# A change to a kernel

A Trainium2 kernel in raw Bass. Each change is traced through the code before it is run; then its result is given, and at the end why.

## The inputs

From the reference program:

~~~python
kernel_name = 'mk_decoder_postln_d1_seqx_r4_e4b050'
~~~

The reference program's inputs, by name, type and shape:

~~~text
x: float32 [16, 128, 256]
ctx_1024: float32 [16, 128, 256]
L0_attn_Wq: float32 [256, 1024]
L0_attn_Wkv: float32 [256, 2048]
L0_attn_Wo: float32 [1024, 256]
L0_attn_bo: float32 [256]
L0_xattn_igate_kernel: float32 [768, 4]
L0_xattn_igate_bias: float32 [4]
L0_xattn_fgate_kernel: float32 [768, 4]
L0_xattn_fgate_bias: float32 [4]
L0_xattn_rms_scale: float32 [64]
L0_ffn_gamma: float32 [256]
L0_ffn_beta: float32 [256]
L0_ffn_Wr: float32 [256, 8]
L0_ffn_br: float32 [8]
L0_ffn_W1: float32 [8, 256, 1024]
L0_ffn_b1: float32 [8, 1024]
L0_ffn_W2: float32 [8, 1024, 256]
L0_ffn_b2: float32 [8, 256]
~~~

## The kernel

This version passes the check below. Parts that the changes do not touch are left out, as marked.

~~~python
from contextlib import ExitStack
import concourse.bass as bass
from concourse import mybir
F32 = mybir.dt.float32
F32R = mybir.dt.float32r
I32 = mybir.dt.int32
U32 = mybir.dt.uint32
ALU = mybir.AluOpType
ACT = mybir.ActivationFunctionType
AX = mybir.AxisListType
P = 128
LN_EPS = 1e-5
MLSTM_EPS = 1e-6
RMS_EPS = 1e-6
class Chain:
    def __init__(self, eng, sem):
        self.eng, self.sem, self.base, self.k = eng, sem, 0, 0
    def start(self, base):
        self.base, self.k = base, 0
    def link(self, ins):
        self.k += 1
        ins.then_inc(self.sem, 1)
        self.eng.wait_ge(self.sem, self.base + self.k)
def decoder_layer(nc, x, ctx, wq, wkv, wo, bo, ig_w, ig_b, fg_w, fg_b, rms, gamma, beta,
                  wr, br, w1, b1, w2, b2, out):
    B, S, D = x.shape
    INNER = wq.shape[1]
    HD = 64
    NH = INNER // HD
    KC = D // P
    PAIRS = B // 2
    STEPS = 4
    IC = INNER // P
    SCALE = float(HD) ** -0.5
    XH = ig_w.shape[1]
    E, _, F = w1.shape
    FC = F // P
    QUADS = B // 4
    N_TILES = (2 * B * S + E + E * (P - 1)) // P
    MAX_E_TILES = B * S // P + 1
    REGION = MAX_E_TILES * P
    N_ROWS = (E + 1) * REGION
    assert S == P and D == 2 * P and NH == 16 and XH == 4 and XH * HD == D and N_TILES % 2 == 0
    es = ExitStack()
    with es:
        def sb(name, shape, dt=F32):
            return es.enter_context(nc.sbuf_tensor(name, shape, dt))
        def sem(name):
            return es.enter_context(nc.semaphore(name))
# ... lines 50 to 52 left out
        def over(area, base, name, words):
            return nc.alloc_sbuf_tensor_at(name, [P, words], F32R, offset=base + area)
        W_WORDS = KC * F + FC * D
        arena_at = nc.sbuf_base
        arena = sb("arena", [P, 4 * W_WORDS])
        RING = 3
        DEPTH = 4
# ... lines 60 to 88 left out
        def carve(area, n):
            v = area[:, off[0]:off[0] + n]
            off[0] += n
            return v
# ... lines 93 to 114 left out
        AUG = P + 2
# ... lines 116 to 121 left out
        BH = B * XH
# ... lines 123 to 152 left out
        GR = 36
# ... lines 154 to 207 left out
        wgtT = [over(0, at, f"wgtT{g}", 4 * S)[0:3 * E, :]
                for g, at in enumerate((ctx_aug_at, ctx_aug_at + 16 * S, xnT_at, x1T_at))]
        wgt3 = xT2[0][:, :, :].rearrange("p c t -> p (c t)")[:, 0:3 * B * E].rearrange("p (b k e) -> p b k e", b=B, k=3)
        gmax_dram = nc.dram_tensor("gmax_dram", [PAIRS, XH, 2 * S], F32, kind="Internal").ap()
        xg_dram = nc.dram_tensor("xg_dram", [N_ROWS, D], F32, kind="Internal").ap()
        y_dram = nc.dram_tensor("y_dram", [N_TILES * P, D], F32, kind="Internal").ap()
        negmx = sb("negmx", [P, 2, 8])
        rsum = sb("rsum", [P, 2, 8])
        rinv = sb("rinv", [P, 2, 8])
        stats = sb("stats", [P, 2, 6])
        mv = sb("mv", [P, 2, 2])
        ve = sb("ve", [P, 2])
        rstd = sb("rstd", [P, 2])
        banks = es.enter_context(nc.psum_tensor("bank", [P, 8 * 512], F32))
        bank = [banks[:, 512 * i:512 * (i + 1)] for i in range(8)]
        ps_ring = [*bank[0:6], bank[7]]
        ps_score = banks[:, 2 * 512:4 * 512]
        ps_pT = banks[:, 4 * 512:6 * 512]
        ps_oT = bank[6]
        ps_wo = bank[7]
        ident_ready = sem("ident_ready")
        x_loaded = sem("x_loaded")
        xs_loaded = sem("xs_loaded")
        wqkv_loaded = [[sem(f"w{kind}{half}_loaded") for kind in "qkv"] for half in range(2)]
        attn_rounded = sem("attn_rounded")
        attn_split = sem("attn_split")
        wo_rounded = sem("wo_rounded")
        wo_split = sem("wo_split")
        x_rounded = sem("x_rounded")
        wo_loaded = sem("wo_loaded")
        bo_loaded = sem("bo_loaded")
        proj_done = sem("proj_done")
        ring_free = [sem(f"ring_free{k}") for k in range(7)]
        scores_done = sem("scores_done")
        max_ready = sem("max_ready")
        exp_done = sem("exp_done")
        pT_done = sem("pT_done")
        pT_copied = sem("pT_copied")
        probs_ready = sem("probs_ready")
        oT_done = sem("oT_done")
        oT_rounded = sem("oT_rounded")
        oT_split = sem("oT_split")
        wo_done = sem("wo_done")
        wo_read = sem("wo_read")
        var_ready = sem("var_ready")
        rstd_ready = sem("rstd_ready")
        x1_ready = sem("x1_ready")
        dve_step = sem("dve_step")
        stats_seen = sem("stats_seen")
        stored = sem("stored")
        zeros_ready = sem("zeros_ready")
        zeros_stored = sem("zeros_stored")
        out_cleared = sem("out_cleared")
        aug_ready = sem("aug_ready")
        ctx_loaded = [sem(f"ctx_loaded{k}") for k in range(2)]
        gw_cleared = sem("gw_cleared")
        small_loaded = sem("small_loaded")
        gws_ready = sem("gws_ready")
        rms_ready = sem("rms_ready")
        gates_read = sem("gates_read")
        abs_done = sem("abs_done")
        expf_done = sem("expf_done")
        lnf_done = sem("lnf_done")
        gmax_ready = sem("gmax_ready")
        gmax_stored = sem("gmax_stored")
        m_ready = sem("m_ready")
        em_ready = sem("em_ready")
        mrep_loaded = [sem(f"mrep_loaded{k}") for k in range(2)]
        decay_done = sem("decay_done")
        masked = sem("masked")
        pool_seen = sem("pool_seen")
        gamma_loaded = sem("gamma_loaded")
        sumsq_ready = sem("sumsq_ready")
        rsq_ready = sem("rsq_ready")
        var2_ready = sem("var2_ready")
        rstd2_ready = sem("rstd2_ready")
        var4_ready = sem("var4_ready")
        rstd4_ready = sem("rstd4_ready")
        xn_ready = sem("xn_ready")
        xn_normed = sem("xn_normed")
        xn_scaled = sem("xn_scaled")
        tot_ready = sem("tot_ready")
        route_exp_in = sem("route_exp_in")
        route_exp_out = sem("route_exp_out")
        counts_in = sem("counts_in")
        slot_ready = sem("slot_ready")
        route_ready = sem("route_ready")
        scattered_early = sem("scattered_early")
        scattered_late = sem("scattered_late")
        early_known = sem("early_known")
        sp_seen = sem("sp_seen")
        w_loaded = [sem(f"w{k + 1}_loaded") for k in range(2)]
        b1_loaded = sem("b1_loaded")
        w_rounded = sem("w_rounded")
        w_split = sem("w_split")
        xgT_rounded = sem("xgT_rounded")
        xgT_split = sem("xgT_split")
        hidT_rounded = sem("hidT_rounded")
        hidT_split = sem("hidT_split")
        xgT_done = sem("xgT_done")
        hid_done = sem("hid_done")
        hid_biased = sem("hid_biased")
        hidT_done = sem("hidT_done")
        y_done = sem("y_done")
        y_rows_ready = sem("y_rows_ready")
        low_gathered = [sem(f"low_gathered{k}") for k in range(4)]
        low_weighed = sem("low_weighed")
        high_added = sem("high_added")
        own_added = sem("own_added")
        low_added = sem("low_added")
        input_doubled = sem("input_doubled")
        y_copied = sem("y_copied")
        z_gathered = sem("z_gathered")
        b2_loaded = sem("b2_loaded")
        c_ready = sem("c_ready")
        csum_done = sem("csum_done")
        dterm_ready = sem("dterm_ready")
        wgtT_done = sem("wgtT_done")
        wgt_rounded = sem("wgt_rounded")
        diag_ready = sem("diag_ready")
        wgt_split = sem("wgt_split")
        wgtT_copied = sem("wgtT_copied")
        part_done = sem("part_done")
        out_ready = sem("out_ready")
        out_scaled = sem("out_scaled")
        consts_ready = sem("consts_ready")
        tri_ready = sem("tri_ready")
        xg_loaded = [sem(f"xg_loaded{k}") for k in range(DEPTH)]
        y_stored = [sem(f"y_stored{k}") for k in range(DEPTH)]
        gathered = [sem(f"gathered{k}") for k in range(PAIRS)]
        shift_ready = sem("shift_ready")
        ZERO_ROWS = N_ROWS // P // (E + 1)
        LOOPED = N_TILES - 12
        BY_POOL = range(0, B, 2)
        assert LOOPED % DEPTH == 0
        def fillers(i, s):
            def of(kind, p, *a):
                return [(kind, p, *a)] if 0 <= p < PAIRS else []
            if s == 0:
                first = [("q", 0, 2), ("k", 0, 2)] if i == 0 else []
                return (first + of("q", i, 3) + of("w", i - 1, 1, 0) + of("w", i - 1, 1, 1),
                        of("k", i, 3) + of("C", i - 1) + of("N", i - 3))
            if s == 1:
                return (of("T", i - 2) + of("L", i - 3) + of("X", i - 1) + of("x", i + 1) + of("v", i, 1, 0),
                        of("v", i, 0, 1) + of("G", i - 1) + of("v", i, 1, 1))
            if s == 2:
                return (of("U", i - 2, 0) + of("q", i + 1, 0) + of("U", i - 2, 1) + of("k", i + 1, 0),
                        of("q", i + 1, 1) + of("k", i + 1, 1) + of("R", i - 3))
            return (of("v", i + 1, 0, 0) + of("S", i - 1) + of("q", i + 1, 2) + of("w", i, 0, 0),
                    of("k", i + 1, 2) + of("w", i, 0, 1))
        A, Y, Z = PAIRS - 3, PAIRS - 2, PAIRS - 1
        DRAIN = [("w", Z, 1, 0), ("C", Z), ("w", Z, 1, 1), ("T", Y), ("X", Z), ("U", Y, 0), ("G", Z), ("U", Y, 1), ("N", A),
                 ("L", A), ("B", Z), ("S", Z), ("T", Z), ("R", A), ("U", Z, 0), ("U", Z, 1), ("N", Y), ("L", Y), ("N", Z),
                 ("L", Z), ("R", Y), ("R", Z)]
        def u_of(p):
            return u2[p == Z]
        def step(s):
            return s // 2, s % 2
        FIRST = [("x", 0), ("q", 0, 0), ("k", 0, 0), ("q", 0, 1), ("k", 0, 1), ("v", 0, 0, 0)]
        ordinal, place, uses = {}, {}, [0] * 7
        for at_end, units in ((False, FIRST + [un for i in range(PAIRS) for s in range(STEPS) for part in fillers(i, s)
                                               for un in part]), (True, DRAIN)):
            turn = 0
            for un in units:
                if un[0] != "w":
                    ordinal[un] = len(ordinal)
                    if not at_end and un[0] in "TLRG":
                        ks = (4, 5) if un[0] == "T" else (6,)
                    else:
                        ks = [(turn + k) % (6 if at_end else 2) for k in range(2 if un[0] in "TB" else 1)]
                        turn += len(ks)
                    place[un] = [(k, uses[k]) for k in ks]
                    for k in ks:
                        uses[k] += 1
        def ring(un):
            return [ps_ring[k] for k, _ in place[un]]
        def done(eng, un):
            eng.wait_ge(proj_done, ordinal[un] + 1)
        def read(eng, un):
            for k, n in place[un]:
                eng.wait_ge(ring_free[k], n + 1)
        EARLY, LATE = 16 * (4 * Z - 1), 16 * 5
        def all_scattered(eng):
            eng.wait_ge(scattered_early, EARLY)
            eng.wait_ge(scattered_late, LATE)
        def bank_of(p):
            return bank[(3, 4, 5, 6, 0, 1, 7, 2)[p]]
        def added(b):
            return bank_of(b // 2)[:, D:2 * D] if b % 2 else y_all[:, 0, b, :]
        block = es.enter_context(nc.Block())
        @block.sync
        def _(sp):
            sp.dma_start(xs[:, :, :], x[0:2].rearrange("b s d -> s b d")).then_inc(xs_loaded, 16)
            wq_v = wq.rearrange("(c p) n -> p c n", p=P)
            wkv_v = wkv.rearrange("(c p) n -> p c n", p=P)
            for half in range(2):
                n = slice(half * 512, (half + 1) * 512)
                for k, (raw, w) in enumerate(((wq_raw, wq_v), (wk_raw, wkv_v[:, :, 0:INNER]), (wv_raw, wkv_v[:, :, INNER:]))):
                    sp.dma_start(raw[:, :, n], w[:, :, n]).then_inc(wqkv_loaded[half][k], 16)
            sp.dma_start(wo_raw, wo.rearrange("(c p) n -> p c n", p=P)).then_inc(wo_loaded, 16)
            sp.dma_start(bo_rep[:, :], bo[None, :].broadcast_to([P, D])).then_inc(bo_loaded, 16)
            sp.dma_start(xres[:, :, :], x.rearrange("b s d -> s b d")).then_inc(x_loaded, 16)
            for k in range(2):
                for b in range(2):
                    sp.dma_start(ctx_aug[:, k, b, :, 1:P + 1], ctx[2 * k + b].rearrange("s (c e) -> s c e", c=KC))\
                        .then_inc(ctx_loaded[k], 16)
            sp.wait_ge(gw_cleared, 1)
            for w, b, r, to in ((ig_w, ig_b, 0, ib), (fg_w, fg_b, 32, fb)):
                sp.dma_start(gw[:, :, r:r + XH], w.rearrange("(c p) n -> p c n", p=P)).then_inc(small_loaded, 16)
                sp.dma_start(to[:, :], b[:, None]).then_inc(small_loaded, 16)
            sp.dma_start(wr_sb[:, :, :], wr.rearrange("(c p) n -> p c n", p=P)).then_inc(small_loaded, 16)
            sp.dma_start(br_rep[:, :], br[None, :].broadcast_to([P, E])).then_inc(small_loaded, 16)
            sp.dma_start(rms_rep[:, :], rms[None, :].broadcast_to([P, HD])).then_inc(small_loaded, 16)
            sp.dma_start(gamma_rep, gamma[None, :].broadcast_to([P, D])).then_inc(gamma_loaded, 16)
            sp.dma_start(beta_rep, beta[None, :].broadcast_to([P, D])).then_inc(gamma_loaded, 16)
            done(sp, ("x", 0))
            sp.dma_start(xs[:, :, :], x[2:4].rearrange("b s d -> s b d")).then_inc(xs_loaded, 16)
            sp.wait_ge(zeros_ready, 1)
            def clear_rows(k):
                sp.dma_start(xg_dram.rearrange("(p r) d -> p r d", p=P)[:, k * ZERO_ROWS:(k + 1) * ZERO_ROWS, :],
                             zeros[:, :].unsqueeze(1).broadcast_to([P, ZERO_ROWS, D])).then_inc(zeros_stored, 16)
            def clear_out(k):
                n = N_TILES // 2
                sp.dma_start(y_dram.rearrange("(p r) d -> p r d", p=P)[:, k * n:(k + 1) * n, :],
                             zeros[:, :].unsqueeze(1).broadcast_to([P, n, D])).then_inc(out_cleared, 16)
            def spread_maxima(p):
                sp.wait_ge(gmax_ready, p + 1)
                sp.dma_start(gmax_dram[p], gmax).then_inc(gmax_stored, 16)
                sp.wait_ge(gmax_stored, 16 * (p + 1))
                if p > 0:
                    done(sp, ("U", p - 1, 1))
                for b in range(2):
                    sp.dma_start(dec[:, b, :, :],
                                 gmax_dram[p:p + 1, :, b * S:(b + 1) * S].broadcast_to([P, XH, S]))\
                        .then_inc(mrep_loaded[b], 16)
            for i in range(PAIRS):
                for s in range(STEPS):
                    if s == 1 and i + 2 < PAIRS:
                        done(sp, ("x", i + 1))
# ... lines 447 to 462 left out
            def row_of(j):
                at = sp.value_load(tile_row[0:1, bass.ds(j, 1)], min_val=0, max_val=N_ROWS - P)
                return bass.ds(at, P)
# ... lines 466 to 477 left out
            def slots(j, z, more):
                if more:
                    rows = row_of(j + DEPTH)
                    sp.wait_ge(xgT_done, j + 1)
                    sp.dma_start(xg[z], xg_dram[rows, :]).then_inc(xg_loaded[z], 16)
                sp.wait_ge(y_copied, j + 1)
                sp.dma_start(y_dram[bass.ds(j * P, P), :], ysb[z]).then_inc(y_stored[z], 16)
# ... lines 485 to 497 left out
        def _(pool):
# ... lines 499 to 522 left out
            def load_raw(e, part):
                if part == 0:
                    pool.dma_start(w_raw[:, 0:KC * F].rearrange("p (c f) -> p c f", c=KC),
                                   w1[e].rearrange("(c p) f -> p c f", p=P)).then_inc(w_loaded[0], 16)
                else:
                    pool.dma_start(w_raw[:, KC * F:].rearrange("p (c n) -> p c n", c=FC),
                                   w2[e].rearrange("(c p) n -> p c n", p=P)).then_inc(w_loaded[1], 16)
            def load_bias(e):
                if e > 0:
                    pool.wait_ge(b1_loaded, 16 * e)
                pool.dma_start(b1_rep[:, e % RING, :], b1[e:e + 1, :].broadcast_to([P, F])).then_inc(b1_loaded, 16)
            def load_after_first(part):
                pool.wait_ge(w_split, part + 1)
                load_raw(1, part)
# ... lines 537 to 558 left out
            def rstd_of_pair(p):
                pool.wait_ge(var_ready, p + 1)
                pool.tensor_tensor(rstd[:, :], ve[:, :], neghalf[:, 0:2], ALU.pow).then_inc(rstd_ready, 1)
            def mask(p, b):
                pool.wait_ge(decay_done, 2 * p + b + 1)
                pool.affine_select(out=dec[:, b, :, :], in_=dec[:, b, :, :], compare_op=ALU.is_ge, fill=0.0, base=0,
                                   pattern=[[0, XH], [1, S]], channel_multiplier=-1).then_inc(masked, 1)
            def head_norm(p):
                pool.wait_ge(sumsq_ready, p + 1)
                pool.tensor_tensor(rsq[:, :], ssq[:, :], neghalf[:, 0:8], ALU.pow).then_inc(rsq_ready, 1)
            def both_norms(p):
                pool.wait_ge(var2_ready, p + 1)
                pool.tensor_tensor(rstd2[:, :], var2[:, :], neghalf[:, 0:4], ALU.pow).then_inc(rstd2_ready, 1)
            def scale_xn(p):
                xn2 = xn_all[:, 2 * p:2 * p + 2, :]
                pool.wait_ge(xn_normed, p + 1)
                pool.tensor_tensor(xn2, xn2, gamma_rep.unsqueeze(1).broadcast_to([P, 2, D]), ALU.mult)\
                    .then_inc(xn_scaled, 1)
                pool.wait_ge(xn_scaled, p + 1)
                pool.tensor_tensor(xn2, xn2, beta_rep.unsqueeze(1).broadcast_to([P, 2, D]), ALU.add)\
                    .then_inc(xn_ready, 1)
            def rstd_of(n):
                pool.wait_ge(var4_ready, n + 1)
                pool.tensor_tensor(rstd4[n % 2][:, :], ve4[n % 2][:, :], neghalf[:, 0:4], ALU.pow).then_inc(rstd4_ready, 1)
            def scatter(p):
                if p == 0:
                    pool.wait_ge(zeros_stored, 16 * (E + 1))
                pool.wait_ge(slot_ready, p + 1)
                if p == Z:
                    pool.wait_ge(scattered_late, 16)
                    pool.sem_inc(pool_seen, 1)
                for b in range(2 * p, 2 * p + 2):
                    for k in range(2):
                        pool.indirect_dma_start(xg_dram, bass.IndirectOffsetOnAxis(ap=slot[:, k, b:b + 1], axis=0),
                                                xn_all[:, b, :], None)\
                            .then_inc(scattered_late if p == Z or (p, b, k) == (A, 2 * A + 1, 1) else scattered_early, 16)
            assert PAIRS == E
            pool.wait_ge(gamma_loaded, 32)
            for i in range(PAIRS):
                for s in range(STEPS):
                    if s == 0 and i >= 2:
                        mask(i - 2, 0)
                    if s == 0 and i >= 3:
                        scale_xn(i - 3)
                    if s == 0 and i >= 2:
                        mask(i - 2, 1)
                    if s == 0 and i >= 1:
                        rstd_of_pair(i - 1)
                    if (i, s) == (Z, 2):
                        done(pool, ("v", Z, 1, 1))
                        for part in range(2):
                            load_raw(0, part)
                    if s == 2 and i >= 2:
                        head_norm(i - 2)
                    if s == 3 and i >= 3:
                        scatter(i - 3)
                    if s == 3 and i >= 2:
                        both_norms(i - 2)
            for b in range(2):
                mask(Y, b)
            rstd_of_pair(Z)
            scale_xn(A)
            load_bias(0)
            load_bias(1)
            load_after_first(0)
            head_norm(Y)
            load_after_first(1)
            for b in range(2):
                mask(Z, b)
            scatter(A)
            both_norms(Y)
            head_norm(Z)
            scale_xn(Y)
            both_norms(Z)
            load_bias(2)
            scatter(Y)
            scatter(Z)
            for k in range(2):
                pool.tensor_copy(wgt3[:, :, k, :], wgt[:, :, :]).then_inc(wgt_rounded, 1)
            pool.wait_ge(wgt_rounded, 2)
            pool.tensor_tensor(wgt3[:, :, 2, :], wgt[:, :, :], wgt3[:, :, 0, :].bitcast(F32), ALU.subtract)\
                .then_inc(wgt_split, 1)
            pool.wait_ge(y_rows_ready, 1)
            for part in range(2):
                rest_of_second(part)
            for part in range(2):
                split(2, part)
            pool.wait_ge(route_ready, 1)
            stores = []
            for e in range(RING, E):
                if e == E - 1:
                    stores = [pool.value_load(stored_by[0:1, at:at + 1], min_val=16, max_val=16 * (N_TILES // DEPTH + 1))
                              for at in range(4 * DEPTH)]
                pool.wait_ge(y_done, pool.value_load(tile_end[0:1, e - RING:e - RING + 1], min_val=1, max_val=N_TILES))
                pool.sem_inc(pool_seen, 1)
                load_bias(e)
                for part in range(2):
                    split(e, part)
                if e == E - 3:
                    pool.tensor_tensor(xres[:, :, :], xres[:, :, :], xres[:, :, :], ALU.add).then_inc(input_doubled, 1)
            for p in range(PAIRS):
                pool.tensor_tensor(diag[:, p, :], ident[:, :], share[:, 1, 2 * p + 1:2 * p + 2].broadcast_to([P, P]), ALU.mult)\
                    .then_inc(diag_ready, 1)
            pool.wait_ge(w_split, 2 * E)
            for k in range(3):
                pool.dma_start(b2_sb[k * E:(k + 1) * E, :], b2).then_inc(b2_loaded, 16)
            def rows_stored(h, k):
                for z in range(DEPTH):
                    pool.wait_ge(y_stored[z], stores[(2 * h + k) * DEPTH + z])
                    pool.sem_inc(pool_seen, 1)
            def gather(k, b, landed):
                pool.indirect_dma_start(y_all[:, k, b, :], None, y_dram,
                                        bass.IndirectOffsetOnAxis(ap=y_row[:, k, b:b + 1], axis=0)).then_inc(landed, 16)
            def add_low(b):
                low = y_all[:, 0, b, :]
                pool.wait_ge(low_gathered[b % 4], 16 * (b // 4 + 1))
                pool.tensor_tensor(low, low, share[:, 0, b:b + 1].broadcast_to([P, D]), ALU.mult).then_inc(low_weighed, 1)
                pool.wait_ge(low_weighed, b // 2 + 1)
                pool.tensor_tensor(low, low, xres[:, b, :], ALU.add).then_inc(low_added, 1)
            pool.wait_ge(input_doubled, 1)
            for b in range(B):
                if b % 8 == 0:
                    rows_stored(b // 8, 0)
                gather(0, b, low_gathered[b % 4])
                if b - 2 in BY_POOL:
                    add_low(b - 2)
            add_low(B - 2)
            for b in range(B):
                if b % 8 == 0:
                    rows_stored(b // 8, 1)
                if b == 0:
                    pool.indirect_dma_start(yz, None, y_dram, bass.IndirectOffsetOnAxis(ap=zslot[:, 0:1], axis=0))\
                        .then_inc(z_gathered, 16)
                gather(1, b, gathered[b // 2])
            for q in range(QUADS):
                rstd_of(q)
            for z in range(DEPTH):
                pool.wait_ge(y_stored[z], 16 * (N_TILES // DEPTH + 1))
        @block.tensor
        def _(pe):
            def three(out, l_hi, l_lo, r_hi, r_lo, start, stop):
                pe.matmul(out, l_hi, r_hi, start=start, stop=False)
                pe.matmul(out, l_hi, r_lo, start=False, stop=False)
                return pe.matmul(out, l_lo, r_hi, start=False, stop=stop)
            def unit(un):
                kind, p, *a = un
                dst = ring(un)[0]
                if kind == "x":
                    pe.wait_ge(xs_loaded, 16 * (p + 1))
                    for c in range(KC):
                        for b in range(2):
                            last = pe.transpose(dst[:, (2 * c + b) * P:(2 * c + b + 1) * P], xs[:, b, c * P:(c + 1) * P],
                                                ident[:, :])
                elif kind in "qk":
                    g, = a
                    if g == 0:
                        read(pe, ("x", p))
                    if p == 0 and g % 2 == 0:
                        pe.wait_ge(attn_split, 3 * (g // 2) + "qk".index(kind) + 1)
                    hi, lo = (wq_hi, wq_lo) if kind == "q" else (wkv_hi, wkv_lo)
                    for j in range(2):
                        n = slice((2 * g + j) * P, (2 * g + j + 1) * P)
                        for c in range(KC):
                            last = three(dst[:, j * 2 * S:(j + 1) * 2 * S], hi[:, c, n], lo[:, c, n],
                                         xT_hi[p % 2][:, c, :], xT_lo[p % 2][:, c, :], c == 0, c == KC - 1)
                elif kind == "v":
                    b, half = a
                    if p == 0:
                        pe.wait_ge(attn_split, 3 * half + 3)
                    t, n = slice(b * S, (b + 1) * S), slice(INNER + half * 512, INNER + (half + 1) * 512)
                    for c in range(KC):
                        last = three(dst[:, :], xT_hi[p % 2][:, c, t], xT_lo[p % 2][:, c, t], wkv_hi[:, c, n], wkv_lo[:, c, n],
                                     c == 0, c == KC - 1)
                elif kind in "XC":
                    if kind == "X":
                        pe.wait_ge(x1_ready, p + 1)
                    else:
                        pe.wait_ge(ctx_loaded[p % 2], 32 * (p // 2 + 1))
                    for c in range(KC):
                        for b in range(2):
                            src = xres[:, 2 * p + b, c * P:(c + 1) * P] if kind == "X" else \
                                ctx_aug[:, p % 2, b, c, 1:P + 1]
                            last = pe.transpose(dst[:, (2 * c + b) * P:(2 * c + b + 1) * P], src, ident[:, :])
                elif kind == "G":
                    pe.wait_ge(gws_ready, 1)
                    if p < Z:
                        pe.wait_ge(wo_read, 2 * (p + 1))
                    read(pe, ("X", p))
                    read(pe, ("C", p))
                    for c in range(KC):
                        pe.matmul(dst[0:GR, 0:2 * S], gw[:, c, :], x1T[p % 2][:, c, :], start=c == 0, stop=False)
                    for c in range(KC):
                        last = pe.matmul(dst[0:GR, 0:2 * S], gws[:, c, :], ctxT[p % 2][:, c, :], start=False,
                                         stop=c == KC - 1)
                elif kind == "S":
                    pe.wait_ge(em_ready, p + 1)
                    for k, rows in enumerate((gdiff, cum)):
                        for b in range(2):
                            at = (2 * k + b) * XH
                            last = pe.transpose(dst[:, at:at + XH], rows[:, b * S:(b + 1) * S], ident[0:XH, 0:XH])
                elif kind == "T":
                    if p < Y:
                        pe.wait_ge(pT_copied, STEPS * (p + 2) + 1)
                    for c in range(KC):
                        for b in range(2):
                            for odd in range(2):
                                r = HD * odd
                                last = pe.matmul(ring(un)[odd][:, (2 * b + c) * S:(2 * b + c + 1) * S],
                                                 ctxT[p % 2][r:r + HD, c, b * S:(b + 1) * S],
                                                 x1T[p % 2][r:r + HD, c, b * S:(b + 1) * S], start=True, stop=True)
                elif kind == "B":
                    pe.wait_ge(gmax_ready, p + 1)
                    for h in range(XH):
                        at = h % 2 * 2 * S
                        last = pe.matmul(ring(un)[h // 2][:, at:at + 2 * S], ident[0:XH, h:h + 1].broadcast_to([XH, P]),
                                         gmax, start=True, stop=True)
                elif kind == "U":
                    b, = a
                    pe.wait_ge(aug_ready, 2)
                    read(pe, ("T", p))
                    for h in range(XH):
                        c, at = h // 2, h % 2 * (HD + 1)
                        last = pe.matmul(dst[:, c * AUG + at:c * AUG + at + HD + 1], dec[:, b, h, :],
                                         ctx_aug[:, p % 2, b, c, at:at + HD + 1], start=True, stop=True)
                elif kind == "N":
                    pe.wait_ge(xn_ready, p + 1)
                    for c in range(KC):
                        for b in range(2):
                            last = pe.transpose(dst[:, (2 * c + b) * P:(2 * c + b + 1) * P],
                                                xn_all[:, 2 * p + b, c * P:(c + 1) * P], ident[:, :])
                elif kind == "L":
                    read(pe, ("N", p))
# ... lines 791 to 869 left out
            def fill(n):
                for _ in range(n):
                    pe.matmul(bank[6][:, 0:P], ident[:, :], ident[:, :], start=True, stop=True)
# ... lines 873 to 894 left out
            def slot_transposes(j, z):
                pe.wait_ge(xg_loaded[z], 4 * (j - z) + 16)
                for c in range(KC):
                    last = pe.transpose(bank[0][:, c * P:(c + 1) * P], xg[z][:, c * P:(c + 1) * P], ident[:, :])
                last.then_inc(xgT_done, 1)
# ... lines 900 to 914 left out
            def hidden_transposes(j, par):
                for half in range(2):
                    pe.wait_ge(hid_biased, 2 * j + half + 1)
                    for c in range(4):
                        f = (4 * half + c) * P
                        last = pe.transpose(bank[3 + half][:, c * P:(c + 1) * P], hid[par][:, f:f + P], ident[:, :])
                    last.then_inc(hidT_done, 1)
            def expert_of(j):
                return pe.value_load(tile_e[0:1, bass.ds(j, 1)], min_val=0, max_val=E - 1)
# ... lines 924 to 940 left out
            def tile(j, z, ahead, e, e_next, look):
                par = z % 2
                if ahead >= 1:
                    hidden(j + 1, 1 - par, 0, e_next)
                hidden_transposes(j, par)
                if ahead >= 1:
                    hidden(j + 1, 1 - par, 1, e_next)
                if ahead >= 2:
                    pe.wait_ge(xgT_split, j + 2)
                    slot_transposes(j + 2, (z + 2) % DEPTH)
                return expert_out(j, par, e, look)
            def shares_transposed(g):
                if g > 0:
                    pe.wait_ge(wgtT_copied, g)
                for b in range(4):
                    last = pe.transpose(bank[7][0:3 * E, b * S:(b + 1) * S],
                                        wgt3[:, 4 * g + b, :, :].rearrange("p k e -> p (k e)").bitcast(F32), ident[:, :])
                last.then_inc(wgtT_done, 1)
# ... lines 959 to 977 left out
            BODY = 8
            LAST = (N_TILES - 2) // BODY * BODY
# ... lines 980 to 988 left out
            def low_in(p):
                pe.wait_ge(low_added, min(p + 1, len(BY_POOL)))
                pe.wait_ge(own_added, 2 * p + 2 - min(p + 1, len(BY_POOL)))
                pe.matmul(bank_of(p)[:, 0:2 * D], ident[:, :], y_all[:, 0, 2 * p:2 * p + 2, :].rearrange("p b n -> p (b n)"),
                          start=True, stop=False)
            def constants_in(p):
                for b in (2 * p, 2 * p + 1):
                    pe.matmul(bank_of(p)[:, b % 2 * D:(b % 2 + 1) * D], wgtT[b // 4][:, b % 4 * S:(b % 4 + 1) * S], c3,
                              start=False, stop=False)
            def high_in(p):
                pe.wait_ge(diag_ready, p + 1)
                pe.wait_ge(gathered[p], 16 * 2)
                pe.matmul(bank_of(p)[:, D:2 * D], diag[:, p, :], y_all[:, 1, 2 * p + 1, :], start=False, stop=True)\
                    .then_inc(part_done, 1)
# ... lines 1003 to 1049 left out
            def copies(part):
                for un in part:
                    copy_unit(un)
# ... lines 1053 to 1061 left out
            def soft_gates(p):
                act.wait_ge(gates_read, p + 1)
                nc.scalar.activation(softp, gmax, ACT.Abs, bias=fb[:, 0:1]).then_inc(abs_done, 1)
                act.wait_ge(abs_done, p + 1)
                nc.scalar.activation(softp, softp, ACT.Exp, scale=-1.0).then_inc(expf_done, 1)
                act.wait_ge(expf_done, p + 1)
                nc.scalar.activation(softp, softp, ACT.Ln, bias=1.0).then_inc(lnf_done, 1)
            def exp_of_m(p):
                act.wait_ge(m_ready, p + 1)
                nc.scalar.activation(cum, cum, ACT.Exp, scale=-1.0).then_inc(em_ready, 1)
            def choice_exp(p):
                act.wait_ge(route_exp_in, p + 1)
                nc.scalar.activation(ex, logit, ACT.Exp).then_inc(route_exp_out, 1)
# ... lines 1075 to 1087 left out
            def round_early(e, part):
                n = (512, D)[part]
                both = w_ring[:, e, part * W_WORDS:(part + 1) * W_WORDS].rearrange("p (g k n) -> p g k n", k=2, n=n)
                act.wait_ge(w_loaded[part], 16 * e + 16)
                nc.scalar.copy(both[:, :, 0, :], w_raw[:, part * KC * F:(part + 1) * KC * F]
                               .rearrange("p (g n) -> p g n", n=n)).then_inc(w_rounded, 1)
# ... lines 1094 to 1149 left out
            act.sem_inc(ring_free[place[("B", Z)][0][0]], 1)
            act.sem_inc(ring_free[place[("B", Z)][1][0]], 1)
# ... lines 1152 to 1160 left out
            def round_xg(j, par):
                act.wait_ge(xgT_done, j + 1)
                nc.scalar.copy(xgT_hi[:, par, :, :], bank[0][:, 0:KC * P].rearrange("p (c t) -> p c t", c=KC))\
                    .then_inc(xgT_rounded, 1)
            def relu(j, par):
                for half in range(2):
                    act.wait_ge(hidT_done, 2 * j + half + 1)
                    nc.scalar.activation(hidT_hi[:, par, 4 * half:4 * half + 4, :],
                                         bank[3 + half][:, :].rearrange("p (c t) -> p c t", c=4), ACT.Relu)\
                        .then_inc(hidT_rounded, 1)
            def copy_shares(g):
                act.wait_ge(wgtT_done, g + 1)
                nc.scalar.copy(wgtT[g], bank[7][0:3 * E, :]).then_inc(wgtT_copied, 1)
# ... lines 1174 to 1197 left out
        def _(dve):
            chain = Chain(dve, dve_step)
            chain.start(0)
            def maxima(n):
                dve.wait_ge(scores_done, n + 1)
                nc.vector.tensor_reduce(negmx[:, n % 2, :], ps_score.rearrange("p (h t) -> p h t", h=8), AX.X, ALU.max,
                                        negate=True).then_inc(max_ready, 1)
            def weights_of(n):
                dve.wait_ge(exp_done, n + 1)
                chain.link(nc.vector.reciprocal(rinv[:, n % 2, :], rsum[:, n % 2, :]))
                p = probs[:, n % 2, :].rearrange("p (h t) -> p h t", h=8)
                nc.vector.tensor_tensor(p, p, rinv[:, n % 2, :].unsqueeze(2).broadcast_to([P, 8, S]), ALU.mult)\
                    .then_inc(probs_ready, 1)
            def rest_x(p):
                dve.wait_ge(x_rounded, p + 1)
                un = ("x", p)
                dve.tensor_tensor(xT_lo[p % 2][:, :, :], ring(un)[0].rearrange("p (c t) -> p c t", c=KC),
                                  xT_hi[p % 2][:, :, :].bitcast(F32), ALU.subtract).then_inc(ring_free[place[un][0][0]], 1)
            def rest_o(n):
                half, b = step(n % STEPS)
                dve.wait_ge(oT_rounded, n + 1)
                hi, lo = (t[:, b, 4 * half:4 * half + 4, :] for t in (oT_hi, oT_lo))
                dve.tensor_tensor(lo, ps_oT.rearrange("p (c t) -> p c t", c=4), hi.bitcast(F32), ALU.subtract)\
                    .then_inc(oT_split, 1)
            def read_wo(i, b):
                dve.wait_ge(wo_done, 2 * i + b + 1)
                nc.vector.tensor_tensor(yln[:, b, :], ps_wo[:, 0:D], bo_rep[:, :], ALU.add).then_inc(wo_read, 1)
# ... lines 1225 to 1236 left out
            def normalise(i):
                dve.wait_ge(rstd_ready, i + 1)
                for b in range(2):
                    last = nc.vector.tensor_scalar(xres[:, 2 * i + b, :], yln[:, b, :], mv[:, b, 0:1],
                                                   rstd[:, b:b + 1], ALU.subtract, ALU.mult)
                last.then_inc(x1_ready, 1)
# ... lines 1243 to 1327 left out
            def over_e(v):
                return v.unsqueeze(2).broadcast_to([P, 2, E])
            def over_b(v):
                return v.unsqueeze(1).broadcast_to([P, 2, E])
# ... lines 1332 to 1339 left out
            def first_choice(p):
                dve.wait_ge(route_exp_out, p + 1)
                dve.tensor_reduce(tot, ex, AX.X, ALU.add).then_inc(tot_ready, 1)
                pick(p, 0)
                dve.wait_ge(tot_ready, p + 1)
                chain.link(dve.scalar_tensor_tensor(ex, hot[:, 0, :, :], -2.0, ex, ALU.mult, ALU.add))
            def pick(p, k):
                pair = slice(2 * p, 2 * p + 2)
                chain.link(dve.tensor_reduce(best[:, k, :], ex, AX.X, ALU.max))
                chain.link(dve.tensor_tensor(is_top, ex, over_e(best[:, k, :]), ALU.is_equal))
                chain.link(dve.tensor_tensor(is_top, is_top, over_b(em8[:, :]), ALU.mult))
                chain.link(dve.tensor_reduce(idx[:, k, pair], is_top, AX.X, ALU.min))
                chain.link(dve.tensor_tensor(hot[:, k, :, :], over_b(em8[:, :]), over_e(idx[:, k, pair]), ALU.is_equal))
# ... lines 1353 to 1365 left out
            def choose(p):
                first_choice(p)
                second_choice(p)
# ... lines 1369 to 1380 left out
            def rest_early(e, part):
                n = (512, D)[part]
                both = w_ring[:, e, part * W_WORDS:(part + 1) * W_WORDS].rearrange("p (g k n) -> p g k n", k=2, n=n)
                dve.wait_ge(w_rounded, 2 * e + part + 1)
                dve.tensor_tensor(both[:, :, 1, :], w_raw[:, part * KC * F:(part + 1) * KC * F]
                                  .rearrange("p (g n) -> p g n", n=n), both[:, :, 0, :].bitcast(F32), ALU.subtract)\
                    .then_inc(w_split, 1)
# ... lines 1388 to 1483 left out
            def bias(j, par, e, half):
                dve.wait_ge(hid_done, 2 * j + half + 1)
                dve.tensor_tensor(hid[par][:, half * 512:(half + 1) * 512], bank[1 + half][:, :],
                                  b1_rep[:, e % RING, half * 512:(half + 1) * 512], ALU.add).then_inc(hid_biased, 1)
            def rows_out(j, z):
                dve.wait_ge(y_done, j + 1)
                dve.wait_ge(y_stored[z], 4 * (j - z) + 16)
                dve.tensor_reduce(ysb[z], bank[5 + z % 2][:, :].rearrange("p (k n) -> p n k", k=2), AX.X, ALU.add)\
                    .then_inc(y_copied, 1)
            def expert_of(j):
                return dve.value_load(tile_e[0:1, bass.ds(j, 1)], min_val=0, max_val=E - 1)
            def rest_xg(j, par):
                dve.wait_ge(xgT_rounded, j + 1)
                dve.tensor_tensor(xgT_lo[:, par, :, :], bank[0][:, 0:KC * P].rearrange("p (c t) -> p c t", c=KC),
                                  xgT_hi[:, par, :, :].bitcast(F32), ALU.subtract).then_inc(xgT_split, 1)
            def rest_hidden(j, par):
                for half in range(2):
                    dve.wait_ge(hidT_rounded, 2 * j + half + 1)
                    hi = hidT_hi[:, par, 4 * half:4 * half + 4, :].rearrange("p c t -> p (c t)")
                    lo = hidT_lo[:, par, 4 * half:4 * half + 4, :].rearrange("p c t -> p (c t)")
                    dve.scalar_tensor_tensor(lo, bank[3 + half][:, :], 0.0, hi.bitcast(F32), ALU.max, ALU.subtract)\
                        .then_inc(hidT_split, 1)
            def tile(j, z, ahead):
                par = z % 2
                if ahead >= 1:
                    e = expert_of(j + 1)
                    bias(j + 1, 1 - par, e, 0)
                rest_hidden(j, par)
                if ahead >= 1:
                    bias(j + 1, 1 - par, e, 1)
                if ahead >= 2:
                    rest_xg(j + 2, par)
                rows_out(j, z)
            w_cnt = wide[:, 0:E * MAX_E_TILES].rearrange("p (e j) -> p e j", e=E)
            chain.link(dve.tensor_tensor(w_cnt, n1[:, 0:E].unsqueeze(2).broadcast_to([P, E, MAX_E_TILES]),
                                         iorow[:, 0:MAX_E_TILES].unsqueeze(1).broadcast_to([P, E, MAX_E_TILES]),
                                         ALU.is_gt))
            chain.link(dve.tensor_reduce(tiles_e, w_cnt, AX.X, ALU.add))
            chain.link(dve.tensor_tensor_scan(ends, tiles_e, tiles_e, 0.0, ALU.add, ALU.max))
            w_tile = wide.rearrange("p (j e) -> p j e", e=E)
            chain.link(dve.tensor_tensor(w_tile, ends.unsqueeze(1).broadcast_to([P, N_TILES, E]),
                                         iotile[:, :].unsqueeze(2).broadcast_to([P, N_TILES, E]), ALU.is_le))
            chain.link(dve.tensor_reduce(tile_f, w_tile, AX.X, ALU.add))
            chain.link(dve.tensor_scalar(tile_e[:, :], tile_f, float(E - 1), None, ALU.min))
            chain.link(dve.tensor_copy(tile_end[:, :], ends))
            chain.link(dve.tensor_scalar(apart, tiles_e, -float(P), float(REGION), ALU.mult, ALU.add))
            chain.link(dve.tensor_tensor(w_tile, w_tile, apart.unsqueeze(1).broadcast_to([P, N_TILES, E]), ALU.mult))
            chain.link(dve.tensor_reduce(first_f, w_tile, AX.X, ALU.add))
            chain.link(dve.tensor_tensor(first_f, first_f, iorow[:, :], ALU.add))
            chain.link(dve.tensor_tensor(y_first[:, :], ends, tiles_e, ALU.subtract))
            dve.tensor_copy(tile_row[:, :], first_f).then_inc(route_ready, 1)
            def rows_of_y():
                chain.link(dve.tensor_scalar(y_first[:, :], y_first[:, :], float(P), None, ALU.mult))
                chain.link(dve.tensor_tensor(own[:, :], y_first[0:3 * E, :], of_row[:, :], ALU.mult))
                chain.link(dve.tensor_reduce(zslot_f[:, :], own[:, :], AX.X, ALU.add))
                chain.link(dve.tensor_copy(zslot[:, :], zslot_f[:, :]))
                chain.link(dve.tensor_tensor(shift[:, :], y_first[:, :], first_row[:, :], ALU.subtract))
                chain.link(dve.tensor_scalar(shift[:, :], shift[:, :], 1.0, None, ALU.add))
                which = idx[:, :, :].rearrange("p k b -> p (k b)")
                wide_of = [P, 2 * B, E]
                chain.link(dve.tensor_tensor(of_idx, em8[:, :].unsqueeze(1).broadcast_to(wide_of),
                                             which.unsqueeze(2).broadcast_to(wide_of), ALU.is_equal))
                chain.link(dve.tensor_tensor(of_idx, of_idx, shift[:, :].unsqueeze(1).broadcast_to(wide_of), ALU.mult))
                chain.link(dve.tensor_reduce(own_row[:, :], of_idx, AX.X, ALU.add))
                chain.link(dve.tensor_tensor(own_row[:, :], own_row[:, :], row_f[:, :, :].rearrange("p k b -> p (k b)"),
                                             ALU.add))
            def shares_of_y():
                both = own_row[:, :].rearrange("p (k b) -> p k b", k=2)
                for k, op in ((0, ALU.min), (1, ALU.max)):
                    dve.tensor_tensor(y_row[:, k, :], both[:, 0, :], both[:, 1, :], op)
                    last = dve.tensor_tensor(part_of[:, k, :], both[:, k, :], both[:, 1 - k, :], ALU.is_lt)
                chain.link(last)
                chain.link(dve.tensor_tensor(part_of[:, :, :], part_of[:, :, :], score[:, :, :], ALU.mult))
                chain.link(dve.tensor_tensor(share[:, 0, :], part_of[:, 0, :], part_of[:, 1, :], ALU.add))
                chain.link(dve.tensor_tensor(part_of[:, :, :], score[:, :, :], part_of[:, :, :], ALU.subtract))
                chain.link(dve.tensor_tensor(share[:, 1, :], part_of[:, 0, :], part_of[:, 1, :], ALU.add))
                chain.link(dve.tensor_scalar(upto, n1[:, E:E + 4], -1.0, 1.0 / P, ALU.add, ALU.mult))
                upto2 = upto.rearrange("p (h k) -> p h k", k=2)
                chain.link(dve.tensor_tensor(upto2, upto2, ends[:, E - 3:E - 1].unsqueeze(1).broadcast_to([P, 2, 2]), ALU.add))
                shape = [P, 4, N_TILES]
                by = wide[:, 0:4 * N_TILES].rearrange("p (k j) -> p k j", j=N_TILES)
                chain.link(dve.tensor_tensor(by, iotile[:, :].unsqueeze(1).broadcast_to(shape),
                                             upto.unsqueeze(2).broadcast_to(shape), ALU.is_le))
                count = tile_f[:, 0:4 * DEPTH]
                chain.link(dve.tensor_reduce(count.rearrange("p (k z) -> p k z", z=DEPTH),
                                             wide[:, 0:4 * N_TILES].rearrange("p (k j z) -> p k z j", j=N_TILES // DEPTH, z=DEPTH),
                                             AX.X, ALU.add))
                dve.tensor_scalar(stored_by[:, :], count, 16.0, 16.0, ALU.mult, ALU.add).then_inc(y_rows_ready, 1)
            rest_xg(0, 0)
            dve.wait_ge(scattered_early, EARLY)
            for half in range(2):
                bias(0, 0, 0, half)
            dve.wait_ge(out_cleared, 32)
            rows_of_y()
            rest_hidden(0, 0)
            all_scattered(dve)
            rest_xg(1, 1)
            shares_of_y()
            for z in range(DEPTH):
                dve.sem_inc(y_stored[z], 16)
            rows_out(0, 0)
            dve.wait_ge(route_ready, 1)
            e1 = expert_of(1)
            for half in range(2):
                bias(1, 1, e1, half)
            rest_xg(2, 0)
            with dve.Fori(0, LOOPED // DEPTH) as t:
                for k in range(1, DEPTH + 1):
                    tile(DEPTH * t + k, k % DEPTH, 2)
            for j in range(LOOPED + 1, N_TILES - 1):
                tile(j, j % DEPTH, min(2, N_TILES - 1 - j))
            def add_own(b):
                dve.wait_ge(low_gathered[b % 4], 16 * (b // 4 + 1))
                dve.scalar_tensor_tensor(y_all[:, 0, b, :], y_all[:, 0, b, :], share[:, 0, b:b + 1], xres[:, b, :],
                                         ALU.mult, ALU.add).then_inc(own_added, 1)
            by_dve = [b for b in range(B) if b not in BY_POOL]
            rest_hidden(N_TILES - 1, (N_TILES - 1) % 2)
            dve.wait_ge(input_doubled, 1)
            for b in by_dve[0:6]:
                add_own(b)
            rows_out(N_TILES - 1, (N_TILES - 1) % DEPTH)
            def normalise_out(q):
                dve.wait_ge(rstd4_ready, q + 1)
                k = q % 2
                dve.scalar_tensor_tensor(shift4[k][:, :], mv4[k][:, :, 0], -1.0, rstd4[k][:, :], ALU.mult, ALU.mult)\
                    .then_inc(shift_ready, 1)
                if q == QUADS - 1:
                    for b in range(2):
                        last = dve.tensor_scalar(xres[:, 4 * q + b, :], added(4 * q + b), mv4[k][:, b, 0:1],
                                                 rstd4[k][:, b:b + 1], ALU.subtract, ALU.mult)
                    last.then_inc(out_ready, 1)
            def add_high(b):
                dve.wait_ge(gathered[b // 2], 16 * 2)
                dve.wait_ge(part_done, b // 2 + 1)
                dve.scalar_tensor_tensor(y_all[:, 0, b, :], y_all[:, 1, b, :], share[:, 1, b:b + 1], bank_of(b // 2)[:, 0:D],
                                         ALU.mult, ALU.add).then_inc(high_added, 1)
            dve.wait_ge(z_gathered, 16)
            dve.wait_ge(b2_loaded, 48)
            dve.tensor_tensor(dterm, yz, b2_sb, ALU.add).then_inc(c_ready, 1)
            dve.wait_ge(c_ready, 1)
            chain.link(dve.tensor_tensor(b2_sb, b2_sb, dterm, ALU.subtract))
            dve.wait_ge(csum_done, 1)
            dve.tensor_tensor(c_hi, b2_sb, bank[2][0:3 * E, 0:D], ALU.add)
            chain.link(dve.tensor_tensor(yz, b2_sb, bank[2][0:3 * E, 0:D], ALU.add))
            dve.scalar_tensor_tensor(c3, c_hi.bitcast(F32), second[:, 0:1], yz, ALU.mult, ALU.add).then_inc(dterm_ready, 1)
            for b in by_dve[6:]:
                add_own(b)
            for q in range(QUADS):
                for b in (4 * q, 4 * q + 2):
                    add_high(b)
                    dve.bn_stats(stats4[:, b % 4 + 1, :], added(b + 1))
                    dve.wait_ge(high_added, b // 2 + 1)
                    last = dve.bn_stats(stats4[:, b % 4, :], added(b))
                chain.link(last)
                for b in range(4):
                    last = dve.bn_aggr(mv4[q % 2][:, b, :], stats4[:, b, :])
                chain.link(last)
                if q > 1:
                    dve.wait_ge(out_scaled, q - 1)
                dve.tensor_scalar(ve4[q % 2][:, :], mv4[q % 2][:, :, 1], LN_EPS, None, ALU.add).then_inc(var4_ready, 1)
                if q:
                    normalise_out(q - 1)
            normalise_out(QUADS - 1)
_INS = ['x', 'ctx_1024', 'L0_attn_Wq', 'L0_attn_Wkv', 'L0_attn_Wo', 'L0_attn_bo', 'L0_xattn_igate_kernel',
        'L0_xattn_igate_bias', 'L0_xattn_fgate_kernel', 'L0_xattn_fgate_bias', 'L0_xattn_rms_scale',
        'L0_ffn_gamma', 'L0_ffn_beta', 'L0_ffn_Wr', 'L0_ffn_br', 'L0_ffn_W1', 'L0_ffn_b1', 'L0_ffn_W2', 'L0_ffn_b2']
_OUTS = [((16, 128, 256), 'float32')]
def kernel(**inputs):
    import numpy as _np
    import concourse.bacc as _bacc
    from concourse import mybir as _mybir
    from concourse.bass_utils import run_bass_kernel_spmd as _run
    nc = _bacc.Bacc("TRN2", target_bir_lowering=False, num_devices=1)
    arrays, args = {}, []
    for name in _INS:
        a = _np.ascontiguousarray(inputs[name])
        arrays[f"in_{name}_dram"] = a
        args.append(nc.dram_tensor(f"in_{name}_dram", a.shape, _mybir.dt.from_np(a.dtype), kind="ExternalInput").ap())
    for i, (shape, dtype) in enumerate(_OUTS):
        dt = _mybir.dt.from_np(_np.dtype(dtype))
        args.append(nc.dram_tensor(f"out_{i}_dram", shape, dt, kind="ExternalOutput").ap())
    decoder_layer(nc, *args)
    r = _run(nc, [arrays], core_ids=[0])
    got = tuple(r.results[0][f"out_{i}_dram"] for i in range(len(_OUTS)))
    return got[0]
~~~

## The check

Each version is built for the chip and then run in the instruction-level simulator with its race detector on. The run must end, and the outputs must be finite and agree with the reference within bounds. A version can fail by a data race, a semaphore race, a deadlock, NaN or inf, wrong values, a read of memory that it has not written, or a refusal by the build. The simulator fills memory that was never written with NaN and refuses most reads of bytes that still belong to an earlier tile.

## Change 1, to the kernel above

~~~diff
--- before.py
+++ after.py
@@ -310,7 +310,7 @@
         hidT_done = sem("hidT_done")
         y_done = sem("y_done")
         y_rows_ready = sem("y_rows_ready")
-        low_gathered = [sem(f"low_gathered{k}") for k in range(4)]
+        low_gathered = [sem(f"low_gathered{b}") for b in range(B)]
         low_weighed = sem("low_weighed")
         high_added = sem("high_added")
         own_added = sem("own_added")
@@ -338,7 +338,7 @@
         shift_ready = sem("shift_ready")
         ZERO_ROWS = N_ROWS // P // (E + 1)
         LOOPED = N_TILES - 12
-        BY_POOL = range(0, B, 2)
+        BY_POOL = (0, 2, 4, 6)
         assert LOOPED % DEPTH == 0
         def fillers(i, s):
             def of(kind, p, *a):
@@ -671,7 +671,7 @@
                                         bass.IndirectOffsetOnAxis(ap=y_row[:, k, b:b + 1], axis=0)).then_inc(landed, 16)
             def add_low(b):
                 low = y_all[:, 0, b, :]
-                pool.wait_ge(low_gathered[b % 4], 16 * (b // 4 + 1))
+                pool.wait_ge(low_gathered[b], 16)
                 pool.tensor_tensor(low, low, share[:, 0, b:b + 1].broadcast_to([P, D]), ALU.mult).then_inc(low_weighed, 1)
                 pool.wait_ge(low_weighed, b // 2 + 1)
                 pool.tensor_tensor(low, low, xres[:, b, :], ALU.add).then_inc(low_added, 1)
@@ -679,10 +679,9 @@
             for b in range(B):
                 if b % 8 == 0:
                     rows_stored(b // 8, 0)
-                gather(0, b, low_gathered[b % 4])
+                gather(0, b, low_gathered[b])
                 if b - 2 in BY_POOL:
                     add_low(b - 2)
-            add_low(B - 2)
             for b in range(B):
                 if b % 8 == 0:
                     rows_stored(b // 8, 1)
@@ -1593,7 +1592,7 @@
             for j in range(LOOPED + 1, N_TILES - 1):
                 tile(j, j % DEPTH, min(2, N_TILES - 1 - j))
             def add_own(b):
-                dve.wait_ge(low_gathered[b % 4], 16 * (b // 4 + 1))
+                dve.wait_ge(low_gathered[b], 16)
                 dve.scalar_tensor_tensor(y_all[:, 0, b, :], y_all[:, 0, b, :], share[:, 0, b:b + 1], xres[:, b, :],
                                          ALU.mult, ALU.add).then_inc(own_added, 1)
             by_dve = [b for b in range(B) if b not in BY_POOL]
~~~

### Trace

1. The hunks in order:
   - Hunk 1: `low_gathered` goes from 4 semaphores to B = 16.
   - Hunk 2: `BY_POOL` goes from the 8 even batches to `(0, 2, 4, 6)`. This moves `by_dve`, `low_added`, `own_added` and `low_in`.
   - Hunk 3: `add_low` waits for `low_gathered[b]` at 16.
   - Hunk 4: each low gather increments its own semaphore, and the trailing `add_low(B - 2)` goes.
   - Hunk 5: `add_own` waits for `low_gathered[b]` at 16.

2. Do 12 more semaphores fit? The printed declarations up to `hidT_done` make 97. `y_done` and `y_rows_ready` make 99, and the old four of `low_gathered` make 103. The list ends with `shift_ready` at 141. The new count is 153, and the Trainium skill's overview gives 256 per NeuronCore, of which some are reserved. The names `low_gathered0` to `low_gathered15` are distinct. Room likely remains.

3. Do the waits match the gathers? `gather(0, b, low_gathered[b])` runs once for every b from 0 to 15 and adds 16. Both consumers wait for 16, the full count of that one DMA. No other DMA increments that semaphore, so a partial count of another gather cannot meet the wait. The Trainium skill's DMA page asks for exactly one semaphore per in-flight slot. Closed by `.then_inc(landed, 16)`.

4. Pool trips. At b = 0 and 1 only gathers run. At b = 2, b - 2 = 0 is in the tuple, so `add_low(0)` runs; b = 4, 6, 8 run `add_low(2)`, `(4)`, `(6)`. At b = 10, 8 is absent. At b = 15, 13 is absent. The removed tail was batch 14, which is now not Pool's. `low_weighed` reaches 1, 2, 3, 4 and the waits `b // 2 + 1` ask for 1, 2, 3, 4. Final `low_added` is 4.

5. DVE trips. `by_dve` becomes [1, 3, 5, 7, 8, 9, 10, 11, 12, 13, 14, 15], 12 entries. The first six are 1, 3, 5, 7, 8, 9; the rest are 10 to 15. Every batch is added exactly once: four by Pool, twelve by DVE. Final `own_added` is 12.

6. PE counts in `low_in`:
   - p = 0: low 1, own 2 - 1 = 1. Batches 0 and 1 are done.
   - p = 3: low 4, own 4. Batches 6 and 7 are done.
   - p = 4: low 4, own 6. Batches 8 and 9 are done.
   - p = 7: low 4, own 12. All are done.

   No count exceeds its total, and each prefix names the right rows.

7. Can the first six DVE adds block `rows_out(N_TILES - 1, ...)`? Batches 8 and 9 need `rows_stored(1, 0)`. The former first six, 9 and 11, needed the same call, since it runs at b = 8. Its threshold comes from `ends[:, E - 3:E - 1]`, whose k = 0 entry leaves the later experts out. Nothing Pool awaits there is new, and `add_low(6)` follows `gather(8)` without a wait on DVE.

8. Could DVE and PE now wait on each other at `csum_done`? DVE waits for it before `by_dve[6:]`. Before, six entries served p = 0 to 5; now six serve p = 0 to 4, and p = 5 needs own 8. If PE issued `low_in(5)` before the matmul that raises `csum_done`, both would stop. PE's tail is left out, so the order cannot be read. The printed code bounds it only to at most six pairs before that matmul. This stays an open risk, with no printed cycle.

9. Operands of the moved adds. `share` is written by DVE's chained `shares_of_y`, and `xres` is doubled by Pool; `dve.wait_ge(input_doubled, 1)` precedes the adds. `y_all[:, 0, b, :]`, `xres` and `share` serve odd batches in the same instruction, in float32 SBUF, with a legal [P, 1] scalar.

10. Is the later overwrite of even rows ordered? `add_high(8)` writes `y_all[:, 0, 8, :]` after `add_own(8)` wrote it and PE read it. `dve.wait_ge(part_done, b // 2 + 1)` follows `high_in`, behind `low_in(4)` with its own count of 6. PE matmuls complete in program order, so the read has ended. The last-quad write of `xres` by `normalise_out` likewise follows `high_added` and these waits.

11. The weighed forecast is a pass. The riskiest new access is DVE's read of gathered rows 8, 10, 12, 14, closed by `dve.wait_ge(low_gathered[b], 16)`. The counts agree for every pair. The remaining doubt is a hang at `csum_done` through the unprinted PE order.

Verdict before the run: it passes the check (chance of passing: 68 in 100).

### Result

The version passed the check.

## Why change 1 passed

A near version failed with a semaphore race:

~~~text
SemaphoreRace: DVE (I-10636) waits for semaphore $202 low_gathered3 >= 32, which can be met by Pool (I-1141) (incremented it to 32) and also by Pool (I-1177) (incremented it to 64): on hardware the wait may pass after either.
~~~

From that version to this one:

~~~diff
--- before.py
+++ after.py
@@ -311,5 +311,5 @@
         y_done = sem("y_done")
         y_rows_ready = sem("y_rows_ready")
-        low_gathered = [sem(f"low_gathered{k}") for k in range(4)]
+        low_gathered = [sem(f"low_gathered{b}") for b in range(B)]
         low_weighed = sem("low_weighed")
         high_added = sem("high_added")
@@ -672,5 +672,5 @@
             def add_low(b):
                 low = y_all[:, 0, b, :]
-                pool.wait_ge(low_gathered[b % 4], 16 * (b // 4 + 1))
+                pool.wait_ge(low_gathered[b], 16)
                 pool.tensor_tensor(low, low, share[:, 0, b:b + 1].broadcast_to([P, D]), ALU.mult).then_inc(low_weighed, 1)
                 pool.wait_ge(low_weighed, b // 2 + 1)
@@ -680,5 +680,5 @@
                 if b % 8 == 0:
                     rows_stored(b // 8, 0)
-                gather(0, b, low_gathered[b % 4])
+                gather(0, b, low_gathered[b])
                 if b - 2 in BY_POOL:
                     add_low(b - 2)
@@ -1593,5 +1593,5 @@
                 tile(j, j % DEPTH, min(2, N_TILES - 1 - j))
             def add_own(b):
-                dve.wait_ge(low_gathered[b % 4], 16 * (b // 4 + 1))
+                dve.wait_ge(low_gathered[b], 16)
                 dve.scalar_tensor_tensor(y_all[:, 0, b, :], y_all[:, 0, b, :], share[:, 0, b:b + 1], xres[:, b, :],
                                          ALU.mult, ALU.add).then_inc(own_added, 1)
~~~

The break in the near version is a DVE wait that a different gather can meet. In the near version `low_gathered[b % 4]` put batches 3, 7, 11 and 15 on `low_gathered3`. `16 * (b // 4 + 1)` asks 32 for batch 7. The message, which supplies the rule, says that wait can be met at 32 (I-1141, by count the gather of 7) and also at 64 (I-1177, by count the gather of 15).

Here `gather(0, b, low_gathered[b])` gives each semaphore one gather of 16, and `add_own` waits `dve.wait_ge(low_gathered[b], 16)`: no later increment exists to meet it. The Trainium skill's DMA page gives the chip's reason: completions of two DMAs in flight on one semaphore can fill a count early, so one semaphore per in-flight slot.

The modulo scheme also stands in the passing kernel. The change drops the stalls `add_low` imposed at b = 10, 12 and 14, so Pool can issue gathers 11 to 15 without them. That pacing likely protected it there; the message does not say, and those waits name even batches only.

The redistribution also counts out: `low_added` reaches 4, `own_added` 12, and `low_in` asks no more.

The trace in hindsight. Step 4 is loose in one place: `rows_stored(0, 0)` also runs at b = 0, so not only gathers run there, which changes no count. Step 3 decided it: one gather per semaphore, 16 waited for and 16 given, so "a partial count of another gather cannot meet the wait". It did not ask what removing the later `add_low` stalls would have done to the old four semaphores. Recounted: 141 + 12 = 153 semaphores, and `low_in(5)` needs own 12 - 4 = 8.

Step 8 rested on PE's left-out tail; the pass settles that no hang at `csum_done` occurred in the simulated run. Step 7's reading of the `rows_stored` threshold rested partly on the left-out computation of `n1`; the run ended, so it did not block there. Chip timing: not run.

To carry over. When work that made the issuing engine wait is moved away from a series of gathers, check whether gathers sharing a semaphore can now meet each other's waits. One semaphore per gather, waited for at its full 16, closes that.
